# Macaron transformer block: half-weighted feed-forward, causal attention, half-weighted feed-forward

A Trainium2 kernel in raw Bass, and a series of changes to it. Each change is traced through the code, then its result is given.

Each engine has a `Queue` that records instructions with `do`, which returns a semaphore and a count when it is given a semaphore, and waits on such tokens with `wait`; the recorded lists are then played on the engines. Each feed-forward phase walks over 8 chunks of 512 tokens in two alternating buffer sets: gate and up products collect in four PSUM banks, the gated result is split into a float32r part `HH` and its remainder `HL`, and `down` sums the products with `WDH` and `WDL` in banks 0 and 7. Products with `WGL` and `WDL` are recorded as `general`; from chunk 1 of the first phase on, a flag computed on the chip selects a branch that leaves them out when both tensors are all zero. Attention runs over 16 groups of four heads; `weigh` sums four heads into the four 32-partition quadrants of one bank, the scalar engine copies that bank to `OS`, and `divide` normalises it.

## The inputs

The reference program's inputs, by name, type and shape:

~~~text
L0_attn_x: float32 [4, 1024, 256]
L0_attn_Wq: float32 [256, 256]
L0_attn_Wk: float32 [256, 256]
L0_attn_Wv: float32 [256, 256]
L0_attn_Wo: float32 [256, 256]
L0_ffn_gate_w: float32 [704, 256]
L0_ffn_up_w: float32 [704, 256]
L0_ffn_down_w: float32 [256, 704]
L0_ffn_gate_s: float32 [704]
L0_ffn_up_s: float32 [704]
L0_ffn_down_s: float32 [256]
~~~

## The kernel

This version passes the check below. Parts that the changes do not touch are left out, as marked.

~~~python
from contextlib import ExitStack
import numpy as np
import concourse.bass as bass
from concourse import mybir
from concourse.alu_op_type import AluOpType as ALU
F32 = mybir.dt.float32
F32R = mybir.dt.float32r
BF16 = mybir.dt.bfloat16
ACT = mybir.ActivationFunctionType
AX = mybir.AxisListType.X
P = 128
B, T, D = 4, 1024, 256
H, HD = 16, 16
INTER = 704
NT = B * T // P
BT = T // P
NI = 6
GUW = 2 * INTER
NG = 4
LAG = 1
CUT = 8
FEW = 0, 7
XTB = 5, 6
DNB = 0, 7
EPS = 1e-5
BIG = 1e30
class Sem:
    def __init__(self, handle):
        self.handle = handle
        self.n = 0
class Queue:
    def __init__(self):
        self.ops = []
        self.seen = {}
    def wait(self, *toks):
        for tok in toks:
            if tok is None:
                continue
            sem, val = tok
            if self.seen.get(sem, 0) < val:
                self.seen[sem] = val
                self.ops.append((None, sem, val))
    def do(self, fn, sem=None, by=1, general=False):
        self.ops.append((fn, sem, by) if not general else (fn, sem, by, True))
        if sem is not None:
            sem.n += by
            return (sem, sem.n)
        return None
    def mark(self):
        return len(self.ops)
    def play(self, eng, a=0, z=None, general=True):
        for op in self.ops[a:z]:
            fn, sem, val = op[:3]
            if len(op) == 4 and not general:
                continue
            if fn is None:
                eng.wait_ge(sem.handle, val)
            else:
                ins = fn()
                if sem is not None:
                    ins.then_inc(sem.handle, val)
class Ring:
    def __init__(self, bufs):
        self.bufs = bufs
        self.free = [[] for _ in bufs]
        self.at = -1
    def take(self):
        self.at = (self.at + 1) % len(self.bufs)
        return self.at, self.bufs[self.at], self.free[self.at]
def macaron(nc, x_in, wgu, wd, wqkv, wo, gsc, usc, dsc, ident_in, cos_in, sin_in, strip_in, out):
    ctx = ExitStack()
    with ctx:
        mem_base = 16512
        cursor = [mem_base]
        def place(name, shape, dt=F32, at=None):
            size = int(np.prod(shape[1:])) * (2 if dt == BF16 else 4)
            off = cursor[0] if at is None else at
            t = nc.alloc_sbuf_tensor_at(name, list(shape), dt, offset=off)
            if at is None:
                cursor[0] = (off + size + 31) // 32 * 32
                assert cursor[0] <= 229344, (name, cursor[0])
            return t
        sems = {}
        def sem(name):
            if name not in sems:
                sems[name] = Sem(ctx.enter_context(nc.semaphore(name)))
            return sems[name]
        PE, DVE, ACTE, POOL, SP = Queue(), Queue(), Queue(), Queue(), Queue()
        tn, ve, sc, gp = nc.tensor, nc.vector, nc.scalar, nc.gpsimd
        psum = ctx.enter_context(nc.psum_tensor("psum", [P, 8, 512], F32))
        X = place("X", [P, NT, D])
        IDT = place("IDT", [P, P])
        COS = place("COS", [P, BT, HD])
        SIN = place("SIN", [P, BT, HD])
        STRIP = place("STRIP", [P, 512])
        DS = place("DS", [P, D])
        GS = place("GS", [P, NI])
        US = place("US", [P, NI])
        NH = place("NH", [P, 4])
        ONE = place("ONE", [P, 1])
        FL = place("FL", [P, 4])
        FS = place("FS", [1, 1])
        FLAG = place("FLAG", [1, 2], mybir.dt.int32)
        WQH = place("WQH", [P, 2, 768], F32R)
        WQL = place("WQL", [P, 2, 768], F32R)
        WOH = place("WOH", [P, 2, D], F32R)
        WOL = place("WOL", [P, 2, D], F32R)
        raw1 = cursor[0]
        R = [place(f"R{i}", [P, BT, 2, 64]) for i in range(4)]
        V = [place("V0", [P, BT, 288])]
        XNA = place("XNa", [P, 2, D])
        LH = [place("LH", [P, 2, 2, P], F32R)]
        LL = [place("LL", [P, 2, 2, P], F32R)]
# ... lines 114 to 119 left out
        Q = [place("Q0", [P, 2, T], F32R)]
        K = [place("K0", [P, 2, 2, T], F32R)]
# ... lines 122 to 130 left out
        PT = [place(f"PT{i}", [P, 4, 512]) for i in range(3)]
        on0 = cursor[0]
        ON = [place(f"ON{i}", [P, BT, D]) for i in range(2)]
        os0 = cursor[0]
        OS = place("OS", [P, 512])
        nm_at = cursor[0]
        NMT = Ring([place("NMT", [8, 512], F32R)])
        NP = [place(f"NP{i}", [P, 2, 8, 4]) for i in range(2)]
        NM = [place(f"NM{i}", [P, 2, 4, 4, 2], F32R) for i in range(2)]
        RC = place("RC", [P, 16])
        ST = place("STa", [P, 2, 6])
        MV = place("MVa", [P, 2, 2])
        VE = place("VEa", [P, 2])
        RS = place("RSa", [P, 2])
        STF = place("STf", [P, 4, 6])
        MVF = place("MVf", [P, 4, 2])
        VEF = place("VEf", [P, 4])
        RSF = place("RSf", [P, 4])
        def f32(ap):
            return ap.bitcast(F32)
        def barrier():
            toks = [(s, s.n) for s in sems.values() if s.n]
            for q in (PE, DVE, ACTE, POOL, SP):
                q.wait(*toks)
        def load(name, dst, src):
            return SP.do(lambda: nc.sync.dma_start(dst, src), sem(name), 16)
        xsrc = x_in.rearrange("b (t p) d -> p (b t) d", p=P)
# ... lines 158 to 160 left out
        def banks(*ids):
            r = Ring([psum[:, i, :] for i in ids])
            r.free = [psfree[i] for i in ids]
            return r
        def release(free, *toks):
            free[:] = [t for t in toks if t is not None]
        def layernorm_stats(tiles, ST, MV, VE, RS, free, tag):
            n = len(tiles)
            DVE.wait(*free)
# ... lines 170 to 176 left out
            v = DVE.do(lambda: ve.tensor_scalar(VE[:, 0:n], MV[:, 0:n, 1], EPS, None, ALU.add), sem("dve_var" + tag))
            POOL.wait(v, nh_tok)
            return POOL.do(lambda: gp.tensor_tensor(RS[:, 0:n], VE[:, 0:n], NH[:, 0:n], ALU.pow), sem("pool_rstd" + tag))
        def normalise(i, t, XN, MV, RS, rstd, tag):
            DVE.wait(rstd)
            return DVE.do(lambda: ve.tensor_scalar(XN[:, i, :], X[:, t, :], MV[:, i, 0:1], RS[:, i:i + 1],
                                                   ALU.subtract, ALU.mult), sem("dve_xn" + tag))
        POOL.do(lambda: gp.memset(ONE[:, :], 1.0), sem("pool_const"))
        nh_tok = POOL.do(lambda: gp.memset(NH[:, :], -0.5), sem("pool_const"))
        marks, flag_tok, raw_read, over = [], [], [], {}
        def flag_of_parts(WGL, WDL, wgl_tok, wdl_tok):
            DVE.wait(*wgl_tok)
            DVE.do(lambda: ve.tensor_reduce(out=FL[:, 0:1], in_=f32(WGL[:, :, :]), axis=mybir.AxisListType.XY, op=ALU.max,
                                            apply_absolute_value=True), sem("dve_flag"))
            DVE.wait(*wdl_tok)
            d = DVE.do(lambda: ve.tensor_reduce(out=FL[:, 1:2], in_=f32(WDL[:, :, :]), axis=mybir.AxisListType.XY,
                                                op=ALU.max, apply_absolute_value=True), sem("dve_flag"))
            DVE.wait(d)
            flag_tok.append(DVE.do(lambda: ve.tensor_scalar(FL[:, 2:4], FL[:, 0:2], 0.0, None, ALU.not_equal),
                                   sem("dve_flag")))
        def flag_of_all():
            PE.wait(flag_tok[0], nh_tok)
            bank, free = psum[:, 0, :], psfree[0]
            PE.wait(*free)
            t = PE.do(lambda: tn.matmul(bank[0:1, 0:2], ONE[:, 0:1], FL[:, 2:4], start=True, stop=True), sem("pe_flag"))
            DVE.wait(t)
            d = DVE.do(lambda: ve.tensor_reduce(out=FS[0:1, 0:1], in_=bank[0:1, 0:2], axis=AX, op=ALU.add), sem("dve_flag"))
            release(free, d)
            DVE.wait(d)
            flag_tok.append(DVE.do(lambda: ve.tensor_copy(FLAG[0:1, 0:1], FS[0:1, 0:1]), sem("dve_flag")))
        def ffn(ph):
            tag = f"_f{ph}"
            here = [None]
            def lay(name, shape, dt=F32, at=None):
                if at is not None:
                    here[0] = at
                size = int(np.prod(shape[1:])) * 4
                t = place(name + tag, shape, dt, at=here[0])
                here[0] += size
                return t
            first = ph == 1
            RG = lay("RG", [P, 2, GUW], at=raw1)
            if first:
                RD = lay("RD", [P, NI, D])
                RQ = lay("RQ", [P, 2, 768])
                RO = lay("RO", [P, 2, D])
                assert here[0] <= rot
                WGH = lay("WGH", [P, 2, GUW], F32R, at=q1)
                at = dict(WGL=None, XH=(gsplit, on0), HH=(qk0, pt0), G=rest1, WDL=on0 + 8192)
            else:
                WGH = lay("WGH", [P, 2, GUW], F32R)
                RD = lay("RD", [P, NI, D], at=rest1)
                at = dict(WGL=qk0, XN=rot, XH=(on0, gsplit), HH=(pt0, vk1), G=q1, T2=os0)
            WGL = lay("WGL", [P, 2, GUW], F32R, at=at["WGL"])
            WDH = lay("WDH", [P, NI, D], F32R)
            if not first:
                WDL = lay("WDL", [P, NI, D], F32R)
            XN = lay("XN", [P, 4, D], at=at.get("XN"))
            assert not first or here[0] <= gsplit
            XH, XL, HH, HL = [], [], [], []
            for i in range(2):
                XH.append(lay(f"XH{i}", [P, 2, 512], F32R, at=at["XH"][i]))
                XL.append(lay(f"XL{i}", [P, 2, 512], F32R))
                HH.append(lay(f"HH{i}", [P, NI, 512], F32R, at=at["HH"][i]))
                HL.append(lay(f"HL{i}", [P, NI, 512], F32R))
            G = [lay(f"G{i}", [P, 512], at=None if i else at["G"]) for i in range(2)]
            HF = [lay(f"HF{i}", [P, 512]) for i in range(2)]
            if first:
                WDL = lay("WDL", [P, NI, D], F32R, at=at["WDL"])
            T2 = [lay(f"T2{i}", [P, 2, D], at=None if i else at.get("T2")) for i in range(2)]
            assert not first or here[0] <= nm_at
            G, HF, T2 = Ring(G), Ring(HF), Ring(T2)
            ST, MV, VE, RS = STF, MVF, VEF, RSF
            xt = banks(*XTB)
            gu = banks(1, 2, 3, 4)
            dn = banks(*DNB)
            need = (lambda name: []) if first else (lambda name: over[name]())
            wg_cols = [(0, 384), (384, 768), (768, 1152), (1152, GUW)]
            wd_rows = [(0, 3), (3, NI)]
            tk = {"id": None, "sc": None, "ds": None}
            rg_tok, rd_tok, wgh_tok, wgl_tok, wdh_tok, wdl_tok = {}, {}, {}, {}, {}, {}
            def load_gate_up():
                src = wgu.rearrange("(k p) n -> p k n", p=P)
                SP.wait(*need("RG"))
                for i, (a, z) in enumerate(wg_cols):
                    rg_tok[i] = load(f"dma_rg{i}" + tag, RG[:, :, a:z], src[:, :, a:z])
            def load_down():
                src = wd.rearrange("(k p) n -> p k n", p=P)
                SP.wait(*need("RD"))
                for i, (a, z) in enumerate(wd_rows):
                    rd_tok[i] = load(f"dma_rd{i}" + tag, RD[:, a:z, :], src[:, a:z, :])
            def loads():
                def load_x(c):
                    tok = load(f"dma_x{c}", X[:, 4 * c:4 * c + 4, :], xsrc[:, 4 * c:4 * c + 4, :])
                    for t in range(4 * c, 4 * c + 4):
                        xtok[t] = tok
# ... lines 273 to 288 left out
            def split(dst_h, dst_l, raw, tok, name):
                if first:
                    ACTE.wait(tok)
                    h = ACTE.do(lambda: sc.activation(dst_h, raw, ACT.Copy), sem("act_wh" + name))
                else:
                    DVE.wait(tok, *need("QK0"))
                    h = DVE.do(lambda: ve.tensor_copy(dst_h, raw), sem("dve_wh" + name))
                POOL.wait(h, *need("QK0"))
                return h, POOL.do(lambda: gp.tensor_tensor(dst_l, raw, f32(dst_h), ALU.subtract), sem("pool_wl" + name))
            def split_gate_up(i):
                c = slice(*wg_cols[i])
                wgh_tok[i], wgl_tok[i] = split(WGH[:, :, c], WGL[:, :, c], RG[:, :, c], rg_tok[i], tag)
            def split_down(i):
                c = slice(*wd_rows[i])
                wdh_tok[i], wdl_tok[i] = split(WDH[:, c, :], WDL[:, c, :], RD[:, c, :], rd_tok[i], tag)
            hz = {}
            def clear(i):
                DVE.wait(*need(f"HH{i}"))
                DVE.do(lambda: ve.memset(f32(HH[i][0:64, 5, :]), 0.0), sem("dve_hz" + tag))
                hz[i] = DVE.do(lambda: ve.memset(f32(HL[i][0:64, 5, :]), 0.0), sem("dve_hz" + tag))
            pe_xT = {}
            xh_tok, xl_tok = {}, {}
            gu_tok, dn_tok = {}, {}
            hl_tok, hh_tok = {}, {}
            st_free = []
            xn_tok = {}
            rstd = {}
            def ln_stats(c):
                rstd[c] = layernorm_stats(range(4 * c, 4 * c + 4), ST, MV, VE, RS, st_free, tag)
            def ln_norm(c, i):
                if i == 0:
                    DVE.wait(pe_xT.get((c - 1, 1)), *need("XN"))
                xn_tok[c, i] = normalise(i, 4 * c + i, XN, MV, RS, rstd[c], tag)
                if i == 3:
                    release(st_free, xn_tok[c, i])
            def transposes(c, kts=(0, 1)):
                PE.wait(tk["id"])
                for kt in kts:
                    _, bank, free = xt.take()
                    PE.wait(*free)
                    for i in range(4):
                        PE.wait(xn_tok[c, i])
                        tok = PE.do(lambda kt=kt, i=i, bank=bank: tn.transpose(
                            bank[:, i * P:(i + 1) * P], XN[:, i, kt * P:(kt + 1) * P], IDT[:, :]),
                            sem("pe_xT" + tag) if i == 3 else None)
                    pe_xT[c, kt] = tok
                    ACTE.wait(tok, gu_tok.get(c - 2), *need(f"XH{c % 2}"))
                    xh_tok[c, kt] = ACTE.do(lambda kt=kt, bank=bank: sc.activation(
                        XH[c % 2][:, kt, :], bank, ACT.Copy), sem("act_xh" + tag))
                    DVE.wait(xh_tok[c, kt], gu_tok.get(c - 2), *need(f"XH{c % 2}"))
                    xl_tok[c, kt] = DVE.do(lambda kt=kt, bank=bank: ve.tensor_tensor(
                        XL[c % 2][:, kt, :], bank, f32(XH[c % 2][:, kt, :]), ALU.subtract), sem("dve_xl" + tag))
                    release(free, xl_tok[c, kt])
            def up_matmuls(c, col, bank, free):
                part = next(i for i, (a, z) in enumerate(wg_cols) if a <= col < z)
                PE.wait(wgh_tok[part], wgl_tok[part], *free)
                parts = [(WGH, XH, 0, xh_tok), (WGL, XH, 0, xh_tok), (WGH, XL, 0, xl_tok),
                         (WGH, XH, 1, xh_tok), (WGL, XH, 1, xh_tok), (WGH, XL, 1, xl_tok)]
                for n, (w, x, kt, ready) in enumerate(parts):
                    PE.wait(ready[c, kt])
                    tok = PE.do(lambda kt=kt, w=w, x=x, n=n: tn.matmul(
                        bank, w[:, kt, col:col + P], x[c % 2][:, kt, :], start=(n == 0), stop=(n == 5)),
                        sem("pe_gu" + tag) if n == 5 else None, general=w is WGL)
                return tok
            def gate_up(c, i):
                _, gb, gfree = gu.take()
                gt = up_matmuls(c, 2 * P * i, gb, gfree)
                if i < 5:
                    _, ub, ufree = gu.take()
                    ut = up_matmuls(c, 2 * P * i + P, ub, ufree)
                    gp_, up_ = slice(0, P), slice(0, P)
                else:
                    ub, ut = gb, gt
                    gp_, up_ = slice(0, 64), slice(64, P)
                _, g, gf = G.take()
                _, hf, hfree = HF.take()
                ACTE.wait(gt, tk["sc"], *gf, *need("G"))
                a = ACTE.do(lambda: sc.activation(g[up_, :], gb[gp_, :], ACT.Silu, scale=GS[gp_, i:i + 1]),
                            sem("act_silu" + tag))
                if i < 5:
                    release(gfree, a)
                DVE.wait(a, ut, tk["sc"], *hfree, *need("G"))
                h = DVE.do(lambda: ve.scalar_tensor_tensor(hf[up_, :], ub[up_, :], US[up_, i:i + 1], g[up_, :],
                                                           ALU.mult, ALU.mult), sem("dve_h" + tag))
                release(ufree if i < 5 else gfree, h)
                release(gf, h)
                DVE.wait(h, hz[c % 2], dn_tok.get((c - 2, 1)), *need(f"HH{c % 2}"))
                hh_tok[c, i] = DVE.do(lambda: ve.tensor_copy(HH[c % 2][up_, i, :], hf[up_, :]), sem("dve_hh" + tag))
                q, en, name = (POOL, gp, "pool_hl") if i < 5 else (DVE, ve, "dve_hl")
                q.wait(hh_tok[c, i], hz[c % 2], dn_tok.get((c - 2, 1)), *need(f"HH{c % 2}"))
                hl_tok[c, i] = q.do(lambda: en.tensor_tensor(
                    HL[c % 2][up_, i, :], hf[up_, :], f32(HH[c % 2][up_, i, :]), ALU.subtract), sem(name + tag))
                release(hfree, hl_tok[c, i])
                if i == 5:
                    gu_tok[c] = ut
            def down(c, pr):
                _, bank, free = dn.take()
                PE.wait(*free)
                for tt in range(2):
                    n = 0
                    s = slice((2 * pr + tt) * P, (2 * pr + tt + 1) * P)
                    for i in range(NI):
                        for h, w, ready in ((HH, WDH, hh_tok), (HH, WDL, hh_tok), (HL, WDH, hl_tok)):
                            PE.wait(ready[c, i], wdl_tok[i // 3], wdh_tok[i // 3])
                            last = n == 17 and tt == 1
                            tok = PE.do(lambda tt=tt, i=i, h=h, w=w, n=n, s=s: tn.matmul(
                                bank[:, tt * D:(tt + 1) * D], h[c % 2][:, i, s], w[:, i, :],
                                start=(n == 0), stop=(n == 17)), sem("pe_dn" + tag) if last else None,
                                general=w is WDL)
                            n += 1
                dn_tok[c, pr] = tok
                _, t2, tfree = T2.take()
                DVE.wait(tok, tk["ds"], *tfree, *need("T2"))
                d = DVE.do(lambda: ve.scalar_tensor_tensor(
                    t2[:, :, :], bank.rearrange("p (a b) -> p a b", a=2), 0.5,
                    DS[:, :].unsqueeze(1).broadcast_to([P, 2, D]), ALU.mult, ALU.mult), sem("dve_t2" + tag))
                release(free, d)
                t = 4 * c + 2 * pr
                q, en, name = (DVE, ve, "dve_x") if (ph, c) == (2, 7) else (POOL, gp, "pool_x")
                q.wait(d, xn_tok[c, 3])
                a = q.do(lambda: en.tensor_tensor(X[:, t:t + 2, :], X[:, t:t + 2, :], t2[:, :, :], ALU.add),
                         sem(name + tag))
                release(tfree, a)
                xtok[t] = xtok[t + 1] = a
                if ph == 2:
                    SP.wait(a)
                    SP.do(lambda: nc.sync.dma_start(xdst[:, t:t + 2, :], X[:, t:t + 2, :]), sem("dma_out"), 16)
            def start():
                return [lambda: ln_stats(0), lambda: ln_norm(0, 0), lambda: ln_norm(0, 1), lambda: ln_norm(0, 2),
                        lambda: ln_norm(0, 3), lambda: transposes(0, (0,)), lambda: transposes(0, (1,))]
            def prepare():
                return ([lambda i=i: split_gate_up(i) for i in range(4)] + [lambda i=i: split_down(i) for i in range(2)])
            def main(beside):
                if not first:
                    marks.append(PE.mark())
                for c in range(8):
                    if first and c == 1:
                        PE.wait(flag_tok[1])
                        marks.append(PE.mark())
                    for i in range(NI):
                        if i == 0 and c < 2:
                            clear(c)
                        gate_up(c, i)
                        if c < 7 and i == 0:
                            ln_stats(c + 1)
                        if i in (1, 2):
                            if c < 7:
                                ln_norm(c + 1, 2 * i - 2)
                                ln_norm(c + 1, 2 * i - 1)
                            if c:
                                down(c - 1, i - 1)
                        if c < 7 and i in ((2, 3) if c else (3, 4)):
                            transposes(c + 1, (i - 2 if c else i - 3,))
                        if first and (c, i) == (0, 2):
                            flag_of_parts(WGL, WDL, list(wgl_tok.values()), list(wdl_tok.values()))
                        if first and (c, i) == (0, 4):
                            flag_of_all()
                        for f in beside.get((c, i), ()):
                            f()
                    if first and c == 1:
                        wq = split(WQH[:, :, :], WQL[:, :, :], RQ[:, :, :], tk["rq"], "_q")
                        wo_ = split(WOH[:, :, :], WOL[:, :, :], RO[:, :, :], tk["ro"], "_o")
                        raw_read.extend([*wgl_tok.values(), *wdl_tok.values(), wq[1], wo_[1]])
                down(7, 0)
                down(7, 1)
                marks.append(PE.mark())
            def last_reads():
                return dict(x0=[gu_tok[6]], x1=[gu_tok.get(7)], h0=[dn_tok[6, 1]], w=[gu_tok.get(7), dn_tok.get((7, 1))],
                            g=G.free[0] + G.free[1] + HF.free[0] + HF.free[1], t2=T2.free[0] + T2.free[1])
            return loads, load_gate_up, load_down, prepare, start, main, last_reads
        def attention():
# ... lines 460 to 465 left out
            def values_ones(i):
                POOL.wait(*raw_read)
                vone[i] = POOL.do(lambda: gp.memset(V[i][:, :, :], 1.0), sem("pool_ones"))
            def keys_zero(i, half):
                n = slice(512 * half, 512 * half + 512)
                ACTE.wait(tab, *qk_free[i, half])
                zero[i, half] = ACTE.do(lambda: sc.activation(
                    K[i][:, :, :, n], STRIP[:, :].unsqueeze(1).unsqueeze(1).broadcast_to([P, 2, 2, 512]), ACT.Copy,
                    scale=0.0), sem(f"act_kz{i}"))
            def keys_ones(i):
                rows = NMT.bufs[0]
                if i == 0:
                    one["rows"] = POOL.do(lambda: gp.memset(f32(rows[0:2, :]), 1.0), sem("pool_ones"))
                POOL.wait(one["rows"], zero[i, 0], zero[i, 1])
                src = f32(rows[0:2, :]).unsqueeze(1).broadcast_to([2, 2, 512])
                for hh in range(2):
# ... lines 482 to 493 left out
            def qkv_steps(b, pr):
# ... lines 495 to 497 left out
                def stats():
                    s["rstd"] = layernorm_stats(tiles, ST, MV, VE, RS, st_free, "_a")
                def norm():
                    DVE.wait(*xn_free)
                    for i, t in enumerate(tiles):
                        s["xn"] = normalise(i, t, XNA, MV, RS, s["rstd"], "_a")
                    release(st_free, s["xn"])
                def turn():
                    s["lh"] = lhs_parts(lambda i, kt: XNA[:, i, kt * P:(kt + 1) * P], s["xn"], xn_free)
                def qk(i):
# ... lines 508 to 521 left out
                    for g in range(NG):
                        POOL.wait(*r_read.get(NG * b + g - 6, []))
                    POOL.wait(d)
                    for g in range(NG):
                        dst = R[(NG * b + g) % 6][:, t, :, :].rearrange("p a (h d) -> p a h d", d=HD)
# ... lines 527 to 534 left out
                def val():
# ... lines 536 to 540 left out
                    release(lfree, tok)
                    ACTE.wait(tok, vone[b % 2], *v_read.get(b - 2, []))
                    v_tok[b] = ACTE.do(lambda: sc.activation(
                        V[b % 2][:, 2 * pr:2 * pr + 2, 0:272].rearrange("p a (h n) -> p a h n", n=17)[:, :, :, 0:16],
                        bank.rearrange("p (a h n) -> p a h n", a=2, n=16), ACT.Copy), sem("act_v"))
                    release(free, v_tok[b])
                return [stats, norm, turn, lambda: qk(0), lambda: qk(1), val]
            def lhs_parts(src, ready, done):
                _, bank, free = use[0].take()
                k, _, lfree = lh.take()
                PE.wait(ready, *free)
                for kt in range(2):
                    for i in range(2):
# ... lines 554 to 565 left out
                return k, hi, lo, lfree
            def product(dst, i, col, n, k, hi, lo, wh, wl, wtok):
                m = 0
                PE.wait(*wtok)
                for kt in range(2):
                    for x, w, need in ((LH, wh, hi), (LL, wh, lo), (LH, wl, hi)):
                        PE.wait(need)
                        tok = PE.do(lambda kt=kt, x=x, w=w, m=m: tn.matmul(
                            dst, x[k][:, kt, i, :], w[:, kt, col:col + n], start=(m == 0), stop=(m == 5)),
                            sem("pe_proj") if m == 5 else None)
                        m += 1
                return tok
            def stack_steps(gr, half):
                b, g = divmod(gr, NG)
                s = {}
                GH, GL, g_read = GH2[half], GL2[half], g_free[half]
                def turn():
                    _, bank, free = use[0].take()
                    PE.wait(r_tok[b, 2 * half], r_tok[b, 2 * half + 1], *free)
                    for i in range(4):
                        src = R[gr % 6][:, 4 * half + i, :, :].rearrange("p a n -> p (a n)")
                        tok = PE.do(lambda i=i, src=src: tn.transpose(bank[:, i * P:(i + 1) * P], src, IDT[:, :]),
                                    sem("pe_zT") if i == 3 else None)
                    r_read.setdefault(gr, []).append(tok)
                    ACTE.wait(tok, *g_read)
                    hi = ACTE.do(lambda: sc.activation(GH[:, :], bank, ACT.Copy), sem("act_gh"))
                    DVE.wait(hi, *g_read)
                    lo = DVE.do(lambda: ve.tensor_tensor(GL[:, :], bank, f32(GH[:, :]), ALU.subtract), sem("dve_gl"))
                    release(free, lo)
                    s["parts"] = hi, lo
                def move():
                    n = slice(512 * half, 512 * half + 512)
                    q, k = Q[gr % 2], K[gr % 2]
                    todo_q, todo_k = [], []
                    for slot, (qs, ks) in enumerate(((GH, GH), (GH, GL), (GL, GH))):
                        for p in range(2):
                            o = 32 * slot
                            todo_q.append((q[o:o + 32, p, n], qs[32 * p:32 * p + 32, :]))
                            for hh in range(2):
                                i, o = 64 + 32 * p + 16 * hh, 32 * slot + 16 * hh
                                todo_k.append((k[o:o + 16, p, hh, n], ks[i:i + 16, :]))
                    toks = []
                    for queue, eng, part, ds in ((SP, nc.sync, todo_q, sem(f"dma_q{half}")),
                                                 (SP, nc.sync, todo_k[:CUT], sem(f"dma_k{half}")),
                                                 (POOL, nc.gpsimd, todo_k[CUT:], sem(f"dma_kp{half}"))):
                        queue.wait(*s["parts"], zero[gr % 2, half], *qk_free[gr % 2, half])
                        tok = None
                        for dst, src in part:
                            tok = queue.do(lambda eng=eng, dst=dst, src=src: eng.dma_start(f32(dst), f32(src)), ds, 16)
                        toks.append(tok)
                    q_tok[gr, half], k_tok[gr, half] = toks[:1], toks[1:]
                    release(g_read, *toks)
                return [turn, move]
            g_free = [[], []]
            def max_steps(gr):
                q, k = Q[gr % 2], K[gr % 2]
                np_, nm = NP[gr % 2], NM[gr % 2]
                def score(t, ch, h):
# ... lines 624 to 643 left out
                    mx[gr] = d
                def shift(c2):
                    t = slice(4 * c2, 4 * c2 + 4)
                    d = mx[gr]
# ... lines 648 to 658 left out
                    nmt[gr, c2] = d
                def rows(c2):
                    _, bank, free = use[0].take()
                    PE.wait(nmt[gr, c2], *free)
# ... lines 663 to 689 left out
            def units(gr):
                return [(gr, c2, j) for c2 in range(2) for j in range(4 * c2 + 4)]
            def expo_steps(u):
# ... lines 693 to 700 left out
                def head(h):
# ... lines 702 to 711 left out
                    if h == 3:
# ... lines 713 to 716 left out
                        if d >= 0:
                            POOL.wait(e)
                            e = POOL.do(lambda: gp.affine_select(
                                out=PT[k][:, :, 0:P], in_=PT[k][:, :, 0:P], compare_op=ALU.is_ge, fill=0.0, base=0,
                                pattern=[[0, 4], [1, P]], channel_multiplier=-1), sem("pool_mask"))
                        pend.append((u, k, skip, n, e))
                return [lambda h=h: head(h) for h in range(4)]
            obank = [None]
            def weigh(done):
                (gr, c2, j), k, skip, n, e = done
                b, g = divmod(gr, NG)
                if j == 0:
                    _, bank, free = ob.take()
                    PE.wait(*free)
                    obank[0] = (bank, free)
                bank, free = obank[0]
                PE.wait(e, v_tok[b], vone[b % 2])
                last = j == 4 * c2 + 3
                for h in range(4):
                    col = 17 * (4 * g + h)
                    v = V[b % 2][:, j, col:col + 32]
                    tok = PE.do(lambda h=h, v=v: tn.matmul(
                        bank[32 * h:32 * h + 32, skip:512], v, PT[k][:, h, 0:n], start=(j == 0), stop=last),
                        sem("pe_pv") if h == 3 else None)
                release(pt_free[k], tok)
                v_read[b] = [tok]
                if last:
                    ACTE.wait(tok, *os_free)
                    o_tok[gr, c2] = ACTE.do(lambda: sc.activation(OS[:, :], bank, ACT.Copy), sem("act_o"))
                    release(free, o_tok[gr, c2])
            os_free, rc_free = [], []
            o_tok = {}
            def divide(gr, c2):
                b, g = divmod(gr, NG)
                _, bank, free = use[0].take()
                PE.wait(o_tok[gr, c2], *free)
                for i in range(4):
                    tok = PE.do(lambda i=i: tn.transpose(bank[:, i * P:(i + 1) * P], OS[:, i * P:(i + 1) * P], IDT[:, :]),
                                sem("pe_oT") if i == 3 else None)
                release(os_free, tok)
                v = bank.rearrange("p (a n) -> p a n", n=32)
                DVE.wait(tok, *rc_free)
                r = DVE.do(lambda: ve.reciprocal(RC[:, :], v[:, :, 16]), sem("dve_rc"))
                DVE.wait(r, *on_free[b % 2])
                dst = ON[b % 2][:, 4 * c2:4 * c2 + 4, 64 * g:64 * g + 64]
                dst = dst.rearrange("p t (h d) -> p t h d", d=HD)
                o = DVE.do(lambda: ve.tensor_tensor(
                    dst, bank.rearrange("p (t h n) -> p t h n", t=4, h=4)[:, :, :, 0:16],
                    RC[:, :].rearrange("p (t h) -> p t h", t=4).unsqueeze(3).broadcast_to([P, 4, 4, HD]), ALU.mult),
                    sem("dve_on"))
                release(rc_free, o)
                release(free, o)
                on_tok[b] = o
            def oproj_steps(b, pr):
                s = {}
                t = 2 * pr
                def turn():
                    dst = []
                    s["lh"] = lhs_parts(lambda i, kt: ON[b % 2][:, t + i, kt * P:(kt + 1) * P], on_tok[b], dst)
                    release(on_free[b % 2], *dst)
                def proj():
# ... lines 778 to 782 left out
                    release(lfree, tok)
                    tt = BT * b + t
                    DVE.wait(tok)
                    d = DVE.do(lambda: ve.tensor_tensor(
                        X[:, tt:tt + 2, :], bank.rearrange("p (a n) -> p a n", a=2), X[:, tt:tt + 2, :], ALU.add),
                        sem("dve_x"))
                    release(free, d)
                    xtok[tt] = xtok[tt + 1] = d
                return [turn, proj]
            wq_tok = [(sem("act_wh_q"), 1), (sem("pool_wl_q"), 1)]
            wo_tok = [(sem("act_wh_o"), 1), (sem("pool_wl_o"), 1)]
            def spread(steps, a, z):
                return [(a + (z - a) * (i + 0.5) / len(steps), f) for i, f in enumerate(steps)]
            def spread_by(steps, a, z):
                whole, at, plan = sum(n for n, _ in steps), 0, []
                for n, f in steps:
                    plan.append((a + (z - a) * (at + n / 2) / whole, f))
                    at += n
                return plan
            late = {}
            def timetable(gr):
                b, g = divmod(gr, NG)
                plan = [(0.55, lambda: divide(gr, 0))]
                if gr:
                    plan += [(0.2, lambda: divide(gr - 1, 1))]
                plan += late.pop(gr)
                if gr + 1 < 4 * NG:
                    (tiles, shift, rows), (tiles1, shift1, rows1) = max_steps(gr + 1)
                    a, m = (0.03, 0.35) if gr else (0.28, 0.52)
                    plan += spread_by(tiles, a, m - 0.02) + [(m - 0.015, shift), (m + 0.03, rows)]
                    plan += spread_by(tiles1, m, 0.9999) + [(0.9999, shift1)]
                    late[gr + 1] = [(0.06, rows1)]
                if gr + 2 < 4 * NG:
                    turn, move = stack_steps(gr + 2, 0)
                    turn1, move1 = stack_steps(gr + 2, 1)
                    plan += [(0.62, turn), (0.73, move), (0.93, turn1)]
                    late[gr + 1] += [(0.07, move1)]
                side = []
                if b + 1 < B:
                    for pr in ((0,) if b else (), (1, 2), (3,), ())[g]:
                        side += qkv_steps(b + 1, pr)
                if b:
                    for pr in ((0,), (), (1,), (2, 3))[g] if b + 1 < B else ((0,), (1,), (2, 3), ())[g]:
                        side += oproj_steps(b - 1, pr)
                plan += spread(side, 0.05, 0.98)
                if gr == 4 * NG - 2:
                    plan += [(0.97, load_gate_up2), (0.98, load_down2)]
                if gr == 4 * NG - 1:
                    plan += spread(prepare2(), 0.1, 0.6) + spread(start2(), 0.6, 0.95)
                return sorted(plan, key=lambda x: x[0])
            over.update(
                RG=lambda: [t for g in range(12, 16) for t in r_read[g]] + v_read[2],
                RD=lambda: r_read[10] + r_read[11],
                QK0=lambda: qk_free[0, 0] + qk_free[0, 1],
                XN=lambda: t1_free,
                XH0=lambda: on_free[0],
                XH1=lambda: g_free[0] + g_free[1],
                G=lambda: qk_free[1, 0] + qk_free[1, 1],
# ... lines 841 to 843 left out
            def first_queries(read):
                turn, move = stack_steps(0, 0)
                turn1, move1 = stack_steps(0, 1)
                def take_over():
                    for half in range(2):
                        g_free[half].extend(read()["x0"])
                        qk_free[0, half].extend(read()["h0"])
                    keys_zero(0, 0)
                return [take_over, turn, lambda: (move(), keys_zero(0, 1)), turn1, move1, lambda: keys_ones(0)]
            def run(read):
# ... lines 854 to 868 left out
                keys_ones(1)
                POOL.wait(*read["w"])
                values_ones(1)
                for n, (_, f) in enumerate(tiles):
# ... lines 873 to 889 left out
            def tail():
                out = [lambda: divide(4 * NG - 1, 1)]
                for pr in range(4):
                    out += oproj_steps(B - 1, pr)
                return out
# ... lines 895 to 933 left out
        def _(eng):
            SP.play(eng)
        @block.gpsimd
        def _(eng):
            POOL.play(eng)
        @block.scalar
        def _(eng):
            ACTE.play(eng)
        @block.vector
        def _(eng):
            DVE.play(eng)
        @block.tensor
        def _(eng):
            PE.play(eng, 0, marks[0])
            flag = nc.tensor.alloc_register("general")
            nc.tensor.reg_load(flag, FLAG[0:1, 0:1])
            for a, z, after in ((marks[0], marks[1], marks[2]), (marks[2], marks[3], None)):
                with nc.tensor.If_ne(flag, 0):
                    PE.play(eng, a, z, general=True)
                with nc.tensor.Else():
                    PE.play(eng, a, z, general=False)
                if after is not None:
                    PE.play(eng, z, after)
def rope_tables():
    half = HD // 2
    inv = (np.float32(1.0) / np.power(np.float32(10000.0), np.arange(half, dtype=np.float32) / np.float32(half)))
    fr = np.arange(T, dtype=np.float32)[:, None] * inv.astype(np.float32)[None, :]
    c, s = np.cos(fr).astype(np.float32), np.sin(fr).astype(np.float32)
    cos = np.concatenate([c, c], axis=1).reshape(BT, P, HD).transpose(1, 0, 2)
    sin = np.concatenate([s, -s], axis=1).reshape(BT, P, HD).transpose(1, 0, 2)
    return np.ascontiguousarray(cos), np.ascontiguousarray(sin)
def kernel(**inputs):
    import concourse.bacc as bacc
    from concourse.bass_utils import run_bass_kernel_spmd as run
    a = {k.replace("L0_", ""): np.asarray(v) for k, v in inputs.items()}
    order = np.concatenate([np.arange(0, HD, 2), np.arange(1, HD, 2)])
    heads = (np.arange(H)[:, None] * HD + order[None, :]).ravel()
    gt, ut = a["ffn_gate_w"].T, a["ffn_up_w"].T
    cols = []
    for i in range(5):
        cols += [gt[:, i * P:(i + 1) * P], ut[:, i * P:(i + 1) * P]]
    cols += [gt[:, 640:704], ut[:, 640:704]]
    dt_ = a["ffn_down_w"].T
    wd = np.zeros((NI * P, D), np.float32)
    wd[0:640] = dt_[0:640]
    wd[704:768] = dt_[640:704]
    gs = np.zeros((P, NI), np.float32)
    us = np.zeros((P, NI), np.float32)
    gs[:, 0:5] = a["ffn_gate_s"][0:640].reshape(5, P).T
    us[:, 0:5] = a["ffn_up_s"][0:640].reshape(5, P).T
    gs[0:64, 5] = a["ffn_gate_s"][640:704]
    us[64:128, 5] = a["ffn_up_s"][640:704]
    cos, sin = rope_tables()
    q, k = np.arange(P)[:, None], np.arange(P)[None, :]
    strip = np.zeros((P, 512), np.float32)
    strip[:, 384:512] = np.where(k > q, np.float32(-BIG), np.float32(0.0))
    arrays = {
        "x": a["attn_x"],
        "wgu": np.concatenate(cols, axis=1),
        "wd": wd,
        "wqkv": np.concatenate([a["attn_Wq"][heads].T, a["attn_Wk"][heads].T, a["attn_Wv"].T], axis=1),
        "wo": a["attn_Wo"].T,
# ... lines 996 to 1005 left out
    args = [nc.dram_tensor(n, v.shape, mybir.dt.from_np(v.dtype), kind="ExternalInput").ap() for n, v in arrays.items()]
    out = nc.dram_tensor("out", (B, T, D), F32, kind="ExternalOutput").ap()
# ... lines 1008 to 1011 left out
~~~

## The check

Each version is built for the chip and then run in the instruction-level simulator with its race detector on. The run must end, and the outputs must be finite and agree with the reference within bounds. A version can fail by a data race (a PSUM bank conflict among them), a semaphore race, a deadlock, NaN or inf, wrong values, a read of memory that it has not written, or a refusal by the build. The simulator fills memory that was never written with NaN and refuses most reads of bytes that still belong to an earlier tile.

## Change 1, to the kernel above

This one passes the check and is taken as given; some later changes start from it.

~~~diff
--- before.py
+++ after.py
@@ -384,18 +384,18 @@
             def down(c, pr):
                 _, bank, free = dn.take()
                 PE.wait(*free)
+                parts = []
+                for i in range(NI):
+                    parts += [(HH, WDH, i, hh_tok), (HH, WDL, i, hh_tok), (HL, WDH, i, hl_tok)]
+                parts = [*parts[:-3], parts[-2], parts[-3]]
                 for tt in range(2):
-                    n = 0
                     s = slice((2 * pr + tt) * P, (2 * pr + tt + 1) * P)
-                    for i in range(NI):
-                        for h, w, ready in ((HH, WDH, hh_tok), (HH, WDL, hh_tok), (HL, WDH, hl_tok)):
-                            PE.wait(ready[c, i], wdl_tok[i // 3], wdh_tok[i // 3])
-                            last = n == 17 and tt == 1
-                            tok = PE.do(lambda tt=tt, i=i, h=h, w=w, n=n, s=s: tn.matmul(
-                                bank[:, tt * D:(tt + 1) * D], h[c % 2][:, i, s], w[:, i, :],
-                                start=(n == 0), stop=(n == 17)), sem("pe_dn" + tag) if last else None,
-                                general=w is WDL)
-                            n += 1
+                    for n, (h, w, i, ready) in enumerate(parts):
+                        PE.wait(ready[c, i], hl_tok[c, 5] if i == 5 else None, wdl_tok[i // 3], wdh_tok[i // 3])
+                        last = n == len(parts) - 1
+                        tok = PE.do(lambda tt=tt, i=i, h=h, w=w, n=n, s=s, last=last: tn.matmul(
+                            bank[:, tt * D:(tt + 1) * D], h[c % 2][:, i, s], w[:, i, :], start=(n == 0), stop=last),
+                            sem("pe_dn" + tag) if last and tt else None, general=w is WDL)
                 dn_tok[c, pr] = tok
                 _, t2, tfree = T2.take()
                 DVE.wait(tok, tk["ds"], *tfree, *need("T2"))
~~~

## Change 2, to the kernel above

~~~diff
--- before.py
+++ after.py
@@ -372,12 +372,13 @@
                                                            ALU.mult, ALU.mult), sem("dve_h" + tag))
                 release(ufree if i < 5 else gfree, h)
                 release(gf, h)
-                DVE.wait(h, hz[c % 2], dn_tok.get((c - 2, 1)), *need(f"HH{c % 2}"))
+                DVE.wait(h, dn_tok.get((c - 2, 1)), *need(f"HH{c % 2}"))
                 hh_tok[c, i] = DVE.do(lambda: ve.tensor_copy(HH[c % 2][up_, i, :], hf[up_, :]), sem("dve_hh" + tag))
-                q, en, name = (POOL, gp, "pool_hl") if i < 5 else (DVE, ve, "dve_hl")
-                q.wait(hh_tok[c, i], hz[c % 2], dn_tok.get((c - 2, 1)), *need(f"HH{c % 2}"))
+                q, en, name = (POOL, gp, "pool_hl") if i < 5 and (c, i) not in ((7, 3), (7, 4)) else (DVE, ve, "dve_hl")
+                dst = HL[c % 2][:, i, :] if i < 5 else HH[c % 2][0:64, 5, :]
+                q.wait(hh_tok[c, i], dn_tok.get((c - 2, 1)), *need(f"HH{c % 2}"))
                 hl_tok[c, i] = q.do(lambda: en.tensor_tensor(
-                    HL[c % 2][up_, i, :], hf[up_, :], f32(HH[c % 2][up_, i, :]), ALU.subtract), sem(name + tag))
+                    dst, hf[up_, :], f32(HH[c % 2][up_, i, :]), ALU.subtract), sem(name + tag))
                 release(hfree, hl_tok[c, i])
                 if i == 5:
                     gu_tok[c] = ut
~~~

The change writes the low part of slab 5 to `HH[c % 2][0:64, 5, :]`, drops the `hz` waits, and moves two subtractions to the vector engine. Two things are to be checked: whether the values in `HH[0:64, 5]` meet the rows of `wd` that the sum needs, and whether every row of `HL` slab 5 that `down` reads has been written by then.

`wd` starts as zeros and takes `dt_[640:704]` only in rows 704:768, so rows 640:704, which face partitions 0:64 of slab 5, stay 0. The low part in `HH[c % 2][0:64, 5, :]` meets zero weights and adds nothing. It also has a new reader. In chunk 0, `hh_tok[0, 5]` is the sixth `dve_hh` increment, made by the `tensor_copy` into rows 64:128. The subtraction into rows 0:64 is a later vector instruction and counts on `dve_hl`.

`down(0, 0)` takes slab 5 as `HH` by `WDH`, `HH` by `WDL`, `HL` by `WDH`. At `n` 15 the tensor engine waits for `dve_hh` at 6 and reads all 128 partitions of `HH`; `hl_tok[0, 5]` is first waited for at `n` 17. Rows 0:64 can be read while being written, a data race.

For `HL` slab 5, `clear` zeroes rows 0:64, and the write of rows 64:128 now goes to `HH`. The read of those unfilled rows comes at `n` 17, after the race. On a chip the race alone meets zero weights and changes no sum; the unfilled rows could.

Verdict: it fails with a data race.

Result: the version failed with a data race.

~~~text
RaceCondition: Single-core race (core 0)
READ(HH0_f1_117) without proper synchronization with prior op WRITE(HH0_f1_117) which is DVE instruction #50, but this READ is only synchronized with DVE instructions through #49.
Prior Instruction I-4673 : DVE TensorTensor wait:S[dve_hh_f1]>=6 out=[dt.float32r@HH0_f1_117_set+2560:[[3072, 64], [1, 512]]] in=[dt.float32@HF1_f1_126_set+32768:[[512, 64], [1, 512]], dt.float32@HH0_f1_117_set+199168:[[3072, 64], [1, 512]]] op=AluOpType.subtract  update:S[dve_hl_f1]++1
Current Instruction I-9816 :  PE Matmult wait:S[dve_hh_f1]>=6 out=[dt.float32@psum_set:[[4096, 128], [1, 256]]] in=[dt.float32r@WDH_f1_113_set+1280:[[1536, 128], [1, 256]], dt.float32r@HH0_f1_117_set+2560:[[3072, 128], [1, 128]]] start_tensor_calc=False stop_tensor_calc=False tile_size=(128, 128) tile_position=(0, 0) 
~~~

## Change 3, on top of change 1

~~~diff
--- before.py
+++ after.py
@@ -238,7 +238,7 @@
                 XH.append(lay(f"XH{i}", [P, 2, 512], F32R, at=at["XH"][i]))
                 XL.append(lay(f"XL{i}", [P, 2, 512], F32R))
                 HH.append(lay(f"HH{i}", [P, NI, 512], F32R, at=at["HH"][i]))
-                HL.append(lay(f"HL{i}", [P, NI, 512], F32R))
+                HL.append(lay(f"HL{i}", [P, NI - 1, 512], F32R))
             G = [lay(f"G{i}", [P, 512], at=None if i else at["G"]) for i in range(2)]
             HF = [lay(f"HF{i}", [P, 512]) for i in range(2)]
             if first:
@@ -301,11 +301,6 @@
             def split_down(i):
                 c = slice(*wd_rows[i])
                 wdh_tok[i], wdl_tok[i] = split(WDH[:, c, :], WDL[:, c, :], RD[:, c, :], rd_tok[i], tag)
-            hz = {}
-            def clear(i):
-                DVE.wait(*need(f"HH{i}"))
-                DVE.do(lambda: ve.memset(f32(HH[i][0:64, 5, :]), 0.0), sem("dve_hz" + tag))
-                hz[i] = DVE.do(lambda: ve.memset(f32(HL[i][0:64, 5, :]), 0.0), sem("dve_hz" + tag))
             pe_xT = {}
             xh_tok, xl_tok = {}, {}
             gu_tok, dn_tok = {}, {}
@@ -372,12 +367,13 @@
                                                            ALU.mult, ALU.mult), sem("dve_h" + tag))
                 release(ufree if i < 5 else gfree, h)
                 release(gf, h)
-                DVE.wait(h, hz[c % 2], dn_tok.get((c - 2, 1)), *need(f"HH{c % 2}"))
+                DVE.wait(h, dn_tok.get((c - 2, 1)), *need(f"HH{c % 2}"))
                 hh_tok[c, i] = DVE.do(lambda: ve.tensor_copy(HH[c % 2][up_, i, :], hf[up_, :]), sem("dve_hh" + tag))
-                q, en, name = (POOL, gp, "pool_hl") if i < 5 else (DVE, ve, "dve_hl")
-                q.wait(hh_tok[c, i], hz[c % 2], dn_tok.get((c - 2, 1)), *need(f"HH{c % 2}"))
+                q, en, name = (POOL, gp, "pool_hl") if i < 5 and (c, i) not in ((7, 3), (7, 4)) else (DVE, ve, "dve_hl")
+                dst = HL[c % 2][:, i, :] if i < 5 else HH[c % 2][0:64, 5, :]
+                q.wait(hh_tok[c, i], dn_tok.get((c - 2, 1)), *need(f"HH{c % 2}"))
                 hl_tok[c, i] = q.do(lambda: en.tensor_tensor(
-                    HL[c % 2][up_, i, :], hf[up_, :], f32(HH[c % 2][up_, i, :]), ALU.subtract), sem(name + tag))
+                    dst, hf[up_, :], f32(HH[c % 2][up_, i, :]), ALU.subtract), sem(name + tag))
                 release(hfree, hl_tok[c, i])
                 if i == 5:
                     gu_tok[c] = ut
@@ -387,7 +383,7 @@
                 parts = []
                 for i in range(NI):
                     parts += [(HH, WDH, i, hh_tok), (HH, WDL, i, hh_tok), (HL, WDH, i, hl_tok)]
-                parts = [*parts[:-3], parts[-2], parts[-3]]
+                parts = [parts[-2], *parts[:-3], parts[-3]]
                 for tt in range(2):
                     s = slice((2 * pr + tt) * P, (2 * pr + tt + 1) * P)
                     for n, (h, w, i, ready) in enumerate(parts):
@@ -426,8 +422,6 @@
                         PE.wait(flag_tok[1])
                         marks.append(PE.mark())
                     for i in range(NI):
-                        if i == 0 and c < 2:
-                            clear(c)
                         gate_up(c, i)
                         if c < 7 and i == 0:
                             ln_stats(c + 1)
@@ -976,7 +970,7 @@
     dt_ = a["ffn_down_w"].T
     wd = np.zeros((NI * P, D), np.float32)
     wd[0:640] = dt_[0:640]
-    wd[704:768] = dt_[640:704]
+    wd[640:704] = wd[704:768] = dt_[640:704]
     gs = np.zeros((P, NI), np.float32)
     us = np.zeros((P, NI), np.float32)
     gs[:, 0:5] = a["ffn_gate_s"][0:640].reshape(5, P).T
~~~

The change stores slab 5's low part in rows 0:64 of `HH`, shortens `HL`, removes `clear`, duplicates 64 `wd` rows, and puts slab 5's `WDL` product first in `down`. Two things are to be checked: whether rows 0:64 of `HH` slab 5 are complete before `down` reads them, and whether the matmul carrying `start` is played under both values of `general`.

Slab 5 of `HH` gets rows 64:128 from the `tensor_copy` behind `hh_tok[c, 5]` and rows 0:64 from the subtraction behind `hl_tok[c, 5]`. The wait in `down` adds `hl_tok[c, 5] if i == 5 else None`, and the new first product has `i` 5. Waits are three-entry tuples, played in either branch, so the slab is complete before its first read.

`parts[-2]` is `(HH, WDL, i, hh_tok)` with `i` 5. Placed first, it has `n` 0, so it carries `start` and is recorded with `general=w is WDL` true. With the flag at 0, `play` skips every four-entry tuple. The first matmul left in each half of the bank is then `HH` by `WDH` of slab 0, with `n` 1 and `start` false.

`down(0, 0)` takes bank 0, where `flag_of_all` has written `bank[0:1, 0:2]`, with a `start` that clears one quadrant's bits. The Trainium skill's page "PSUM — Partial Sum Buffer" says that bits are all set after `nrt_init` and that a matmul without `first_mm` adds where the bit is set. The group therefore accumulates onto PSUM words that were never written.

Verdict: it reads memory that it has not written, or goes out of bounds.

Result: the version read memory that it had not written, or went out of bounds.

~~~text
RuntimeError: Attempt to read data for psum tensor psum (id: 1) accessed memory that's partially uninitialized
~~~

## Change 4, on top of change 1

~~~diff
--- before.py
+++ after.py
@@ -238,7 +238,7 @@
                 XH.append(lay(f"XH{i}", [P, 2, 512], F32R, at=at["XH"][i]))
                 XL.append(lay(f"XL{i}", [P, 2, 512], F32R))
                 HH.append(lay(f"HH{i}", [P, NI, 512], F32R, at=at["HH"][i]))
-                HL.append(lay(f"HL{i}", [P, NI, 512], F32R))
+                HL.append(lay(f"HL{i}", [P, NI - 1, 512], F32R))
             G = [lay(f"G{i}", [P, 512], at=None if i else at["G"]) for i in range(2)]
             HF = [lay(f"HF{i}", [P, 512]) for i in range(2)]
             if first:
@@ -301,11 +301,6 @@
             def split_down(i):
                 c = slice(*wd_rows[i])
                 wdh_tok[i], wdl_tok[i] = split(WDH[:, c, :], WDL[:, c, :], RD[:, c, :], rd_tok[i], tag)
-            hz = {}
-            def clear(i):
-                DVE.wait(*need(f"HH{i}"))
-                DVE.do(lambda: ve.memset(f32(HH[i][0:64, 5, :]), 0.0), sem("dve_hz" + tag))
-                hz[i] = DVE.do(lambda: ve.memset(f32(HL[i][0:64, 5, :]), 0.0), sem("dve_hz" + tag))
             pe_xT = {}
             xh_tok, xl_tok = {}, {}
             gu_tok, dn_tok = {}, {}
@@ -372,12 +367,13 @@
                                                            ALU.mult, ALU.mult), sem("dve_h" + tag))
                 release(ufree if i < 5 else gfree, h)
                 release(gf, h)
-                DVE.wait(h, hz[c % 2], dn_tok.get((c - 2, 1)), *need(f"HH{c % 2}"))
+                DVE.wait(h, dn_tok.get((c - 2, 1)), *need(f"HH{c % 2}"))
                 hh_tok[c, i] = DVE.do(lambda: ve.tensor_copy(HH[c % 2][up_, i, :], hf[up_, :]), sem("dve_hh" + tag))
-                q, en, name = (POOL, gp, "pool_hl") if i < 5 else (DVE, ve, "dve_hl")
-                q.wait(hh_tok[c, i], hz[c % 2], dn_tok.get((c - 2, 1)), *need(f"HH{c % 2}"))
+                q, en, name = (POOL, gp, "pool_hl") if i < 5 and (c, i) not in ((7, 3), (7, 4)) else (DVE, ve, "dve_hl")
+                dst = HL[c % 2][:, i, :] if i < 5 else HH[c % 2][0:64, 5, :]
+                q.wait(hh_tok[c, i], dn_tok.get((c - 2, 1)), *need(f"HH{c % 2}"))
                 hl_tok[c, i] = q.do(lambda: en.tensor_tensor(
-                    HL[c % 2][up_, i, :], hf[up_, :], f32(HH[c % 2][up_, i, :]), ALU.subtract), sem(name + tag))
+                    dst, hf[up_, :], f32(HH[c % 2][up_, i, :]), ALU.subtract), sem(name + tag))
                 release(hfree, hl_tok[c, i])
                 if i == 5:
                     gu_tok[c] = ut
@@ -426,8 +422,6 @@
                         PE.wait(flag_tok[1])
                         marks.append(PE.mark())
                     for i in range(NI):
-                        if i == 0 and c < 2:
-                            clear(c)
                         gate_up(c, i)
                         if c < 7 and i == 0:
                             ln_stats(c + 1)
@@ -976,7 +970,7 @@
     dt_ = a["ffn_down_w"].T
     wd = np.zeros((NI * P, D), np.float32)
     wd[0:640] = dt_[0:640]
-    wd[704:768] = dt_[640:704]
+    wd[640:704] = wd[704:768] = dt_[640:704]
     gs = np.zeros((P, NI), np.float32)
     us = np.zeros((P, NI), np.float32)
     gs[:, 0:5] = a["ffn_gate_s"][0:640].reshape(5, P).T
~~~

The change stores slab 5's low part in rows 0:64 of `HH`, shortens `HL` to five slabs, removes `clear`, and repeats 64 rows of `wd`. Two things are to be checked: whether rows 0:64 of `HH` slab 5 are written before `down` reads them and not overwritten until it has, and whether each half of that slab meets its right rows in `WDH` and `WDL`.

For `i` 5, `up_` is `slice(64, P)`: the `tensor_copy` fills rows 64:128 of `HH` slab 5 and the subtraction, after waiting for `hh_tok[c, 5]`, fills rows 0:64. Together they cover 128 partitions in every chunk, so `clear` has nothing left to supply. In `down` each slab 5 product waits for `hh_tok[c, 5]` and `hl_tok[c, 5]`. The next writers of that buffer, in chunk `c + 2`, both wait for `dn_tok` of `(c, 1)`, carried by the last matmul of `down(c, 1)`; matmuls complete in program order, so all reads are over.

Slab 5 of `wd` is rows 640:768, and both halves now hold `dt_[640:704]`. Partition `64 + j` has the high part of feature `640 + j`, partition `j` its remainder, and both face the same weight row in `WDH` and in `WDL`. One product adds high and low parts.

`parts` uses `HL` only for slabs 0 to 4. The tiles laid after each `HL`, `XH1` and `G0`, have explicit addresses, so nothing moves. `start` and `stop` stay on `WDH` products, played in both branches.

Verdict: it passes the check.

Result: the version passed the check.
